# A change to a kernel

A Trainium2 kernel in raw Bass. Each change is traced through the code before it is run; then its result is given, and at the end why.

## The inputs

The reference program's inputs, by name, type and shape:

~~~text
L0_attn_hidden_states: float32 [32, 256, 128]
L0_attn_rel_pos: float32 [1]
L0_attn_Wq: float32 [128, 128]
L0_attn_Wk: float32 [128, 128]
L0_attn_Wv: float32 [128, 128]
L0_attn_Wo: float32 [128, 128]
L0_ffn_w_router: float32 [16, 128]
L0_ffn_gate_up_proj: float32 [16, 128, 512]
L0_ffn_down_proj: float32 [16, 256, 128]
L0_ffn_w_gate: float32 [256, 128]
L0_ffn_w_up: float32 [256, 128]
L0_ffn_w_down: float32 [128, 256]
L1_attn_Wq: float32 [128, 128]
L1_attn_bq: float32 [128]
L1_attn_Wk: float32 [128, 128]
L1_attn_bk: float32 [128]
L1_attn_Wv: float32 [128, 128]
L1_attn_bv: float32 [128]
L1_attn_Wo: float32 [128, 128]
L1_attn_bo: float32 [128]
L1_ffn_attention_mask: float32 [4, 1, 512, 512]
L1_ffn_position_ids: int32 [4, 512]
L1_ffn_router_w: float32 [128, 1]
L1_ffn_router_b: float32 [1]
L1_ffn_wq: float32 [128, 128]
L1_ffn_wk: float32 [128, 128]
L1_ffn_wv: float32 [128, 128]
L1_ffn_wo: float32 [128, 128]
L1_ffn_w1: float32 [128, 512]
L1_ffn_w2: float32 [512, 128]
L1_ffn_ln1: float32 [128]
L1_ffn_ln2: float32 [128]
~~~

## The kernel

This version passes the check below. Parts that the changes do not touch are left out, as marked.

~~~python
from contextlib import ExitStack
import numpy as np
import concourse.bass as bass
from concourse import mybir
F32 = mybir.dt.float32
BF16 = mybir.dt.bfloat16
I32 = mybir.dt.int32
U32 = mybir.dt.uint32
ALU = mybir.AluOpType
ACT = mybir.ActivationFunctionType
AX = mybir.AxisListType
P = 128
B, S, D = 32, 256, 128
TPS = S // P
NT = B * TPS
# ... lines 16 to 26 left out
EARLY = B - 4
# ... lines 28 to 35 left out
def pipeline(engine, steps, n, first, turns=2):
# ... lines 37 to 48 left out
    for it in range(n, n + 1 + max(lag for _, lag in steps)):
# ... lines 50 to 72 left out
def retention_phase(nc, w, keep):
    with Memory(nc) as m:
        x_sb, h2_all, h2T_all, logits_all = keep["x"], keep["h2"], keep["h2T"], keep["logits"]
        ident = keep["ident"]
# ... lines 77 to 164 left out
        FIRST_LOADS = ((ident, "ident"), (wq, "r_wq"), (wk, "r_wk"), (wv, "r_wv"), (q_scale, "q_scale"), (k_decay, "k_decay"))
# ... lines 166 to 170 left out
        def _(sp):
# ... lines 172 to 192 left out
        def _(pool):
# ... lines 194 to 234 left out
        def _(dve):
# ... lines 236 to 313 left out
        def _(act):
# ... lines 315 to 365 left out
        def _(pe):
            pe.wait_ge(loaded, LOADED)
            def transpose_h(s, p, r):
# ... lines 369 to 371 left out
                for t in range(TPS):
                    ins = nc.tensor.transpose(ps_turns[:, 0, t * P:(t + 1) * P], h[:, p, t], ident[:])
# ... lines 374 to 426 left out
            def transpose_h2(s, p, r):
# ... lines 428 to 430 left out
                for t in range(TPS):
                    ins = nc.tensor.transpose(ps_tail[:, t * P:(t + 1) * P], h2[:, p, t], ident[:])
# ... lines 433 to 441 left out
def constants():
# ... lines 443 to 452 left out
    return {"decay": f(decay), "q_decay": f(q_decay), "k_decay": f(k_decay), "own_head": f(own), "q_scale": f(q_scale),
            "ident": f(np.eye(P))}
# ... lines 455 to 471 left out
def mixture_phase(nc, w, keep, block, holder):
    with Memory(nc, holder) as m:
        x_sb, h2_all, h2T_all, logits = keep["x"], keep["h2"], keep["h2T"], keep["logits"]
        ident, w_up = keep["ident"], keep["expert_up"]
        sorted_in, y_rows, ids = keep["sorted_in"], keep["y_rows"], keep["ids"]
        tables_of = keep["tables"]
        before, rank, tile_no = tables_of["before"], tables_of["rank"], tables_of["tile_no"]
# ... lines 479 to 508 left out
        bank = [banks[:, i] for i in range(8)]
# ... lines 510 to 543 left out
        def _(sp):
            sp.dma_start(w_down[:], w["ed"]).then_inc(down_loaded, 16)
            for name, to in keep["late"].items():
# ... lines 547 to 560 left out
            sp.wait_ge(late_loaded, 16 * len(keep["late"]))
        @block.gpsimd
        def _(pool):
# ... lines 564 to 587 left out
        def _(dve):
# ... lines 589 to 593 left out
            late = slice(EARLY * TPS, NT)
            LATE_TILES = NT - EARLY * TPS
            over_experts = lambda a: a[:, late].unsqueeze(2).to_broadcast([P, LATE_TILES, NE])
            over_tiles = lambda a: a[:].unsqueeze(1).to_broadcast([P, LATE_TILES, NE])
            nc.vector.tensor_reduce(best[:, late], logits[:, late], AX.X, ALU.max).then_inc(best_done, 1)
            dve.wait_ge(best_done, 1)
            chained(nc.vector.tensor_tensor(work[:, late], logits[:, late], over_experts(best), ALU.is_equal))
            chained(nc.vector.tensor_tensor(work[:, late], work[:, late], over_tiles(rank), ALU.mult))
            chained(nc.vector.tensor_reduce(first[:, late], work[:, late], AX.X, ALU.max))
            nc.vector.tensor_tensor(chosen[:, late], over_tiles(rank), over_experts(first),
# ... lines 604 to 683 left out
        def _(act):
# ... lines 685 to 715 left out
        def _(pe):
# ... lines 717 to 756 left out
            def read_experts(first):
                pairs = range(first, min(first + RING, NX // PAIR))
                _, values = nc.values_load_multi_w_load_instructions(
# ... lines 760 to 769 left out
            def transpose_xe(t, p, r):
                after(pe, xe_loaded[p], 16 * (r + 1))
                after(pe, xeT_copied, t - 1)
                for j in range(PAIR):
                    ins = nc.tensor.transpose(bank[6 + p % 2][:, j * P:(j + 1) * P], xe[:, p, j, 0:D], ident[:])
# ... lines 775 to 782 left out
            def transpose_hidden(t, p, r):
# ... lines 784 to 787 left out
                for j in range(PAIR):
                    for f in range(EB):
                        ins = nc.tensor.transpose(bank[4][:, (j * EB + f) * P:(j * EB + f + 1) * P],
                                                  hidden_e[:, p % 2, j, f * P:(f + 1) * P], ident[:])
# ... lines 792 to 819 left out
UNIT = 4
# ... lines 821 to 828 left out
SLOT_OF = {(kind, j): slot for kind, j, _, slot in UNITS}
# ... lines 830 to 833 left out
def attention_phase(nc, w, keep, out, block, holder):
    with Memory(nc, holder) as m:
        x_sb, given = keep["x"], keep["h2"]
        ident = keep["ident"]
        y_loaded = keep["y_loaded"]
        late = keep["late"]
        wq, wk, wv, wo = late["a_wq"], late["a_wk"], late["a_wv"], late["a_wo"]
        bq, bk, bv, bo, router = late["a_bq"], late["a_bk"], late["a_bv"], late["a_bo"], late["d_rw"]
# ... lines 842 to 859 left out
        part_dram = nc.dram_tensor("part_dram", (2, HALVES, SLOTS, AD, HH, S), BF16, kind="Internal").ap()
# ... lines 861 to 882 left out
        slots = [m.psum(f"a_slot{i}", [P, UNIT, S]) for i in range(3)]
# ... lines 884 to 908 left out
        m_filled = m.sem("a_m_filled")
        m_read = m.sem("a_m_read")
# ... lines 911 to 941 left out
        def _(sp):
# ... lines 943 to 955 left out
            def store_parts(s, p, r):
                slots = lambda half, first, end: part_dram[p, half, first:end].rearrange("a d h s -> (d h) a s")
                rows = lambda half: part[half * HH * AD:(half + 1) * HH * AD, p].rearrange("r w a s -> r (w a) s")
                after(sp, part_step, 8 * s + 4)
                for half in range(HALVES):
                    after(sp, filled[p][half], twice(8 * FILLS, r))
                    sp.dma_start(slots(half, 2 * PARTS, SLOTS), rows(half)[:, PARTS:2 * PARTS - 1]
                                 ).then_inc(part_stored[p][half], 16)
                after(sp, part_step, 8 * (s + 1))
                for half in range(HALVES):
                    sp.dma_start(slots(half, 0, 2 * PARTS), rows(half)).then_inc(part_stored[p][half], 16)
# ... lines 967 to 996 left out
        def _(pool):
# ... lines 998 to 1089 left out
        def _(dve):
# ... lines 1091 to 1093 left out
            nc.vector.tensor_copy(ident_b[:], ident[:])
# ... lines 1095 to 1123 left out
            def maximum(j):
                half, t, g = j // 4, j % 4 // 2, j % 2
                def step(s, p, r):
# ... lines 1127 to 1129 left out
                    nc.vector.tensor_reduce(neg_max[:, p, half, t, g * UNIT:(g + 1) * UNIT], slots[SLOT_OF["m", j]][:],
# ... lines 1131 to 1147 left out
                                        ).then_inc(y_added, 1)
            def y_is_added(s, p, r):
                after(dve, y_added, s + 1)
            def stats3_of(s, p, r):
                for t in range(TPS):
                    nc.vector.bn_stats(stats3[:, p, t], x_sb[:, s * TPS + t, :]).then_inc(stats3_part, 1)
            def settle3(s, p, r):
                after(dve, stats3_part, TPS * (s + 1))
            def moments3(s, p, r):
                for t in range(TPS):
                    ins = nc.vector.bn_aggr(mv3[:, p, t], stats3[:, p, t])
                ins.then_inc(stats3_done, 1)
            def add_up(s, p, r):
                after(dve, product_done, s + 1)
                nc.vector.tensor_reduce(w_tok[:, bass.ds(s * TPS, TPS)], product[:, p], AX.X, ALU.add).then_inc(w_done, 1)
            pipeline(dve, [(given_added, 0), (maximum(0), 4), (add_up, 9), (add_y, 7), (maximum(1), 4),
                           (maximum(2), 4), (moments3, 8), (stats_of, 0), (y_is_added, 7), (maximum(3), 4),
                           (normalise, 6), (maximum(4), 4), (moments, 1), (stats3_of, 7), (maximum(5), 4),
                           (settle3, 7), (maximum(6), 4), (settle, 0), (moments_early, 0), (maximum(7), 4),
                           (preset_v_pad, 2)], B, B)
        @block.scalar
        def _(act):
            act.wait_ge(y_loaded[0], 16)
            act.wait_ge(weights_ready, 1)
            nc.scalar.preload_act_table(ACT.Exp)
            def copy_hT(s, p, r):
                after(act, hT_done, s + 1)
                after(act, v_done, s - 1)
                nc.scalar.copy(hT[:, p], ps_misc[:, 0:S]).then_inc(hT_copied, 1)
            def copy_v(s, p, r):
                after(act, v_done, s + 1)
                after(act, v_padded, s - 1)
                nc.scalar.copy(v_tok[:, p], ps_misc[:, 0:S].rearrange("p (t d) -> p t d", t=TPS)).then_inc(v_copied, 1)
            def norm(s, p, r):
                after(act, shift_done, s + 1)
                after(act, hT_done, s - 1)
                for t in range(TPS):
                    ins = nc.scalar.activation(h[:, p, t], x_sb[:, s * TPS + t, :], ACT.Identity,
                                               bias=shift[:, p, t:t + 1], scale=rstd[:, p, t:t + 1])
                ins.then_inc(h_done, 1)
            def copy_qk(s, p, r):
                after(act, qk_done, s + 1)
                after(act, part_step, 8 * (s - 1))
                nc.scalar.activation(qk[:, p, 0], ps_misc[:, 0:S], ACT.Identity, bias=bq_scaled[:], scale=SCALE)
                nc.scalar.activation(qk[:, p, 1], ps_misc[:, S:], ACT.Identity, bias=bk[:]).then_inc(qk_copied, 1)
            def copy_maxT(half):
                def step(s, p, r):
                    after(act, maxT_done, HALVES * s + half + 1)
                    after(act, max_in[1 - p][half], 16 * (r + p))
                    nc.scalar.copy(max_T[:, half], ps_misc[:].bitcast(BF16)[0:PARTS * HH, 0:S]).then_inc(maxT_copied, 1)
                return step
            def exponential(j):
                def step(s, p, r):
                    after(act, e_filled, M_UNITS * s + j + 1)
                    after(act, o_done, AG * s + j // 2 - 1)
                    nc.scalar.activation(pT[:, j % PT_RING], slots[SLOT_OF["e", j]][:], ACT.Exp).then_inc(e_read, 1)
                return step
            def copy_o(half):
                def step(s, p, r):
                    after(act, o_done, AG * s + 2 * half + 2)
                    after(act, otok_done, s)
                    nc.scalar.copy(oT_pad[:, half], ps_o[:, half]).then_inc(o_copied, 1)
                return step
            def copy_oT(s, p, r):
                after(act, oT_done, s + 1)
                after(act, y_done, s - 1)
                nc.scalar.copy(oT[:, p], ps_misc[:, 0:S]).then_inc(oT_copied, 1)
            def norm3(s, p, r):
                after(act, shift3_done, s + 1)
                for t in range(TPS):
                    ins = nc.scalar.activation(given[:, s * TPS + t, 0:D], x_sb[:, s * TPS + t, :], ACT.Identity,
                                               bias=shift3[:, p, t:t + 1], scale=rstd3[:, p, t:t + 1])
                ins.then_inc(h3_done, 1)
            pipeline(act, [(copy_qk, 1), (exponential(4), 4), (copy_maxT(0), 3), (copy_o(0), 4),
                           (exponential(5), 4), (exponential(6), 4), (copy_v, 1), (exponential(7), 4),
                           (copy_oT, 5), (exponential(0), 3), (norm, 0), (copy_maxT(1), 3), (exponential(1), 3),
                           (copy_o(1), 4), (copy_hT, 0), (exponential(2), 3), (exponential(3), 3),
                           (norm3, 6)], B, B)
        @block.tensor
        def _(pe):
# ... lines 1228 to 1233 stand in the diff
                found = set()
                for back in range(1, 2 * M_UNITS + 1):
                    other, i, other_lag, other_slot = UNITS[(at - back) % (2 * M_UNITS)]
                    if other_slot != slot or other in found or found and not isinstance(s, int):
                        continue
                    found.add(other)
                    s_other = s + lag - other_lag - (1 if back > at else 0)
                    after_most(pe, m_read if other == "m" else e_read, M_UNITS * s_other + i + 1, ALL_M)
# ... lines 1242 to 1247 stand in the diff
                    for q in range(UNIT):
                        head = g * UNIT + q
                        ins = nc.tensor.matmul(slots[SLOT_OF["m", j]][:, q],
                                               q_stack[0:QK_ROWS, p, half, head, t * P:(t + 1) * P],
                                               k_stack[0:QK_ROWS, p, half, head], start=True, stop=True)
                    ins.then_inc(m_filled, 1)
                return step
            def for_exponential(j):
                half, g, t = j // 4, j % 4 // 2, j % 2
                def step(s, p, r):
                    if j == 0 and isinstance(s, int) and s == 0:
                        pe.wait_ge(ones_in, 16 * 2 * HALVES)
                    if j % 4 == 0:
                        after(pe, max_in[p][half], 16 * (r + 1))
                    free_slot("e", j, s)
                    for q in range(UNIT):
                        head = g * UNIT + q
                        ins = nc.tensor.matmul(slots[SLOT_OF["e", j]][:, q],
                                               k_stack[0:EXP_ROWS, p, half, head, t * P:(t + 1) * P],
                                               q_stack[0:EXP_ROWS, p, half, head], start=True, stop=True)
                    ins.then_inc(e_filled, 1)
                return step
            def values(g):
                def step(s, p, r):
                    if g == 0:
                        after(pe, v_padded, s + 1)
                    if g % 2 == 0:
                        after(pe, o_copied, HALVES * s + g // 2)
                    after(pe, e_read, M_UNITS * s + 2 * g + 2)
                    for t in range(TPS):
                        for q in range(UNIT):
                            ins = nc.tensor.matmul(ps_o[q * APAD:(q + 1) * APAD, g // 2], v_pad[:, p, t, g * UNIT + q],
                                                   pT[:, (2 * g + t) % PT_RING, q], start=g % 2 == 0 and t == 0,
                                                   stop=g % 2 == 1 and t == TPS - 1, skip_group_check=True)
                    ins.then_inc(o_done, 1)
                return step
            TURNS = (("v", 2, v_copied, 1, 0), ("oT", 6, oT_copied, 1, 0), ("y", 6, y_added, 1, 0),
                     ("max1", 4, maxT_copied, 2, 1), ("hT", 1, hT_copied, 1, 0), ("token", 5, otok_copied, 1, 0),
                     ("qk", 1, qk_copied, 1, 0), ("max0", 3, maxT_copied, 2, 0))
            def misc_free(name, s):
                at = [turn[0] for turn in TURNS].index(name)
                lag = TURNS[at][1]
                for n, (_, other_lag, read, per, which) in enumerate(TURNS):
                    if isinstance(s, int) or n == (at - 1) % len(TURNS):
                        other = s + lag - other_lag - (1 if n >= at else 0)
                        if isinstance(s, int):
                            if other < 0:
                                continue
                            other = min(other, B - 1)
                        after(pe, read, per * other + which + 1)
            def transpose_h(s, p, r):
                after(pe, h_done, s + 1)
                misc_free("hT", s)
                for t in range(TPS):
                    ins = nc.tensor.transpose(ps_misc[:, t * P:(t + 1) * P], h[:, p, t], ident[:])
                ins.then_inc(hT_done, 1)
            def transpose_max(half):
                def step(s, p, r):
                    after(pe, max_step, 8 * s + 4 * half + 4)
                    misc_free(f"max{half}", s)
                    for t in range(TPS):
                        ins = nc.tensor.transpose(ps_misc[:].bitcast(BF16)[0:PARTS * HH, t * P:(t + 1) * P],
                                                  max_part[:, half, t].rearrange("p a h -> p (a h)"), ident_b[:])
                    ins.then_inc(maxT_done, 1)
                return step
            def by_token(s, p, r):
                after(pe, o_copied, HALVES * (s + 1))
                misc_free("token", s)
                for t in range(TPS):
                    for half in range(HALVES):
                        n = t * HALVES + half
# ... lines 1319 to 1324 stand in the diff
                nc.tensor.matmul(ps_misc[:, S:], wk[:], hT[:, p], start=True, stop=True).then_inc(qk_done, 1)
            def project_v(s, p, r):
                after(pe, hT_copied, s + 1)
                misc_free("v", s)
                for t in range(TPS):
                    ins = nc.tensor.matmul(ps_misc[:, t * D:(t + 1) * D], hT[:, p, t * P:(t + 1) * P], wv[:],
                                           start=True, stop=True)
                ins.then_inc(v_done, 1)
            def transpose_o(s, p, r):
                after(pe, otok_copied, s + 1)
                misc_free("oT", s)
                for t in range(TPS):
                    ins = nc.tensor.transpose(ps_misc[:, t * P:(t + 1) * P],
                                              o_tok[:, p, t], ident[:])
                ins.then_inc(oT_done, 1)
            def output(s, p, r):
                after(pe, oT_copied, s + 1)
                misc_free("y", s)
                for t in range(TPS):
                    ins = nc.tensor.matmul(ps_misc[:, t * D:(t + 1) * D], oT[:, p, t * P:(t + 1) * P], wo[:],
                                           start=True, stop=True)
                ins.then_inc(y_done, 1)
            pipeline(pe, [(for_exponential(6), 5), (project_v, 2), (for_maximum(7), 4), (for_exponential(7), 5),
                          (values(2), 5), (for_maximum(0), 3), (transpose_o, 6), (for_exponential(0), 4),
                          (for_maximum(1), 3), (output, 6), (for_exponential(1), 4), (for_maximum(2), 3),
                          (transpose_max(1), 4), (values(3), 5), (transpose_h, 1), (for_exponential(2), 4),
                          (for_maximum(3), 3), (for_exponential(3), 4), (by_token, 5), (values(0), 4),
                          (for_maximum(4), 3), (project_qk, 1), (for_maximum(5), 3), (for_exponential(4), 4),
                          (for_maximum(6), 3), (transpose_max(0), 3), (values(1), 4),
                          (for_exponential(5), 4)], B, B)
def by_half(weight):
    return np.ascontiguousarray(weight.reshape(-1, HALVES, HH, AD).transpose(0, 1, 3, 2).reshape(-1, D))
def by_pair(rows):
    return np.ascontiguousarray(rows.reshape(HALVES, 2, UNIT, AD, -1).transpose(0, 2, 1, 3, 4).reshape(D, -1))
SEL = S // 8
GB = P // SEL
G = B // GB
HG = 4
QUADS = D // SEL
HQ = SEL // AD
UNITS_D = 2 * QUADS
FF = 512
FB = FF // P
LATE = {"a_wq": [P, D], "a_wk": [P, D], "a_wv": [P, D], "a_wo": [P, D], "a_bq": [P, 1], "a_bk": [P, 1], "a_bv": [P, D],
        "a_bo": [P, D], "d_rw": [P, D], "d_rb": [P, 1], "d_wqkv": [P, 3 * D], "d_wo": [P, D],
        "d_ln1": [P, 1], "d_ln2": [P, 1], "d_own_k": [P, HQ], "d_own_v": [P, HQ], "d_pick": [B, GB, G],
        "d_row": [P, G], "d_row_ids": [P, G], "d_real": [P, 1], "d_inv": [P, AD // 2], "d_column": [P, TPS]}
IDS = 4
RMS_EPS = 1e-6
TWO_PI = 2 * np.pi
C1 = 6.28125
C2 = float(np.float32(np.round((TWO_PI - C1) * 2.0 ** 21) / 2.0 ** 21))
C3 = float(TWO_PI - C1 - C2)
ROUND = 1.5 * 2.0 ** 23
LOWEST = -3.0e38
UNREAL = -3.3e38
def routed_phase(nc, w, keep, out):
    with Memory(nc) as m:
        x_sb, table, w_tok = keep["x"], keep["h2"], keep["w_tok"]
        ident = keep["ident"]
        WT = D + 1
        t = keep["late"]
        w1 = m.sbuf("d_w1", [P, FF])
        w2 = m.sbuf("d_w2", [P, FB, D])
        pos_i = m.sbuf("d_pos_i", [P, NT], I32)
        half_pow = m.sbuf("d_half_pow", [P, HG])
        ones_b = m.sbuf("d_ones_b", [B, P], BF16)
        w_row = m.sbuf("d_w_row", [B, S])
        top = m.sbuf("d_top", [B, SEL])
        top_u = m.sbuf("d_top_u", [B, SEL], U32)
        top_i = m.sbuf("d_top_i", [B, SEL])
        coef_row = m.sbuf("d_coef_row", [B, SEL])
        spread_i = m.sbuf("d_spread_i", [B, B, SEL], BF16)
        row_f = m.sbuf("d_row_f", [P, G])
        rows = m.sbuf("d_rows", [P, G], I32)
        row_ids_f = m.sbuf("d_row_ids_f", [P, G])
        rows_ids = m.sbuf("d_rows_ids", [P, G], I32)
        w_sel = m.sbuf("d_w_sel", [P, G])
        coef = m.sbuf("d_coef", [P, G])
        one_hot = m.sbuf("d_one_hot", [P, TPS, B * SEL])
# ... lines 1405 to 1503 left out
        def _(sp):
# ... lines 1505 to 1509 left out
        def _(pool):
# ... lines 1511 to 1538 left out
        def _(dve):
# ... lines 1540 to 1555 left out
            for half in range(2):
                v.tensor_tensor(spread_i[:, some_b[half]], top_i[:].unsqueeze(1).to_broadcast([B, B // 2, SEL]),
                                ident[0:B, some_b[half]].unsqueeze(2).to_broadcast([B, B // 2, SEL]), ALU.mult
# ... lines 1559 to 1707 left out
        def _(act):
# ... lines 1709 to 1828 left out
        def _(pe):
            for c in range(TPS):
                ins = nc.tensor.transpose(ps[0:B, 0, c * P:(c + 1) * P], w_tok[:].rearrange("p (b c) -> p b c", c=TPS)[:, :, c],
                                          ident[:])
# ... lines 1833 to 1846 left out
            def transpose_xn(n, value):
                bank = T2_BANK[n % 2] if n >= 2 else 2 + n
                pe.wait_ge(xn_done, n + 1)
                for i in range(HG):
                    ins = nc.tensor.transpose(ps[:, bank, i * P:(i + 1) * P], value[:, n % 2 * HG + i], ident[:])
                ins.then_inc(xnT_done, 1)
            def project_qk(half):
                pe.wait_ge(xnT_copied, half + 1)
                pe.wait_ge(h_copied, half + 1)
                for i in range(HG):
                    ins = nc.tensor.matmul(ps[:, 4 + 2 * half + i // 2, i % 2 * 2 * D:(i % 2 + 1) * 2 * D],
                                           xnT[:, half * HG + i], t["d_wqkv"][:, 0:2 * D], start=True, stop=True)
                ins.then_inc(qk_done, 1)
            def transpose_mask(n):
                pe.wait_ge(clamped, n // 2 + 1)
                for i in range(2):
                    for c in range(TPS):
                        ins = nc.tensor.transpose(ps[:, (0, 1, 6, 7)[n], (i * TPS + c) * P:(i * TPS + c + 1) * P],
                                                  mask_rows[:, 2 * n + i, c * P:(c + 1) * P], ident[:])
# ... lines 1866 to 1877 left out
            def transpose_qk(half):
                pe.wait_ge(roped, half + 1)
                after(pe, k_ready, half)
                for which in range(2):
                    for i in range(HG):
                        ins = nc.tensor.transpose(ps[:, 2 + which, i * P:(i + 1) * P],
                                                  qk[:, i, which * AH:(which + 1) * AH].rearrange("p h e -> p (h e)"), ident[:])
# ... lines 1885 to 1899 left out
            def project_v(g):
# ... lines 1901 to 1906 left out
                for b in range(GB):
                    for h in range(HQ):
                        ins = nc.tensor.matmul(ps[h * SEL:(h + 1) * SEL, V_BANK[g], b * D:(b + 1) * D],
                                               xnT[:, g, b * SEL:(b + 1) * SEL], t["d_wqkv"][:, 2 * D:3 * D],
                                               start=True, stop=True)
                ins.then_inc(v_done, 1)
            def transpose_prob(u):
                pe.wait_ge(exp_done, u + 1)
                for i in range(HG):
                    ins = nc.tensor.transpose(ps[:, BANK[u], i * P:(i + 1) * P],
                                              prob[:, u, i].rearrange("p h j -> p (h j)"), ident[:])
# ... lines 1918 to 1932 left out
            def transpose_o(half):
                pe.wait_ge(normed, QUADS * (half + 1))
                for i in range(HG):
                    ins = nc.tensor.transpose(ps[:, OT_BANK[half], i * P:(i + 1) * P],
                                              o_tok[:, half * HG + i].rearrange("p a n -> p (a n)"), ident[:])
# ... lines 1938 to 2057 left out
def two_layers(nc, w, out):
    with Memory(nc) as m:
        internal = lambda name, rows, width: nc.dram_tensor(name, (rows, width), F32, kind="Internal").ap()
        keep = {"x": m.sbuf("x", [P, NT, D]), "h2": m.sbuf("h2", [P, NT, W]), "ident": m.sbuf("ident", [P, P]),
# ... lines 2062 to 2064 left out
        keep["late"] = {name: m.sbuf(name, shape) for name, shape in LATE.items()}
        early = Memory(nc).__enter__()
        keep.update(h2T=early.sbuf("h2T", [P, B * S]), ids=early.sbuf("ids", [P, NX + NT]), logits=early.sbuf("logits", [P, NT, NE]),
                    expert_up=early.sbuf("expert_up", [P, NE, 2 * EF]), best=early.sbuf("best", [P, NT]),
                    first=early.sbuf("first", [P, NT]), work=early.sbuf("work", [P, NT, NE]),
                    chosen=early.sbuf("chosen", [P, NT, NE], BF16),
                    tables={"rank": early.sbuf("rank", [P, NE]), "before": early.sbuf("before", [P, P]),
                            "tile_no": early.sbuf("tile_no", [1, NX]),
# ... lines 2073 to 2082 left out
def layouts(inputs):
# ... lines 2084 to 2088 left out
    w = {**constants(), **constants2(), **constants4(),
# ... lines 2090 to 2099 left out
         "d_wqkv": np.concatenate([f1["wq"], f1["wk"], f1["wv"]], 1), "d_wo": f1["wo"],
# ... lines 2101 to 2117 left out
~~~

## The check

Each version is built for the chip and then run in the instruction-level simulator with its race detector on. The run must end, and the outputs must be finite and agree with the reference within bounds. A version can fail by a data race, a semaphore race, a deadlock, NaN or inf, wrong values, a read of memory that it has not written, or a refusal by the build. The simulator fills memory that was never written with NaN and refuses most reads of bytes that still belong to an earlier tile.

## Change 1, to the kernel above

~~~diff
--- before.py
+++ after.py
@@ -1228,6 +1228,11 @@
             pe.wait_ge(y_loaded[0], 16)
             nc.tensor.matmul(ps_misc[:, 0:D], bv[:], wo[:], start=True, stop=True).then_inc(bias_sum, 1)
             pe.wait_ge(weights_ready, 1)
+            EARLY_PRODUCTS, FIRST_SCORES = 5, 7
+            def keep_warm(times):
+                for _ in range(times):
+                    nc.tensor.matmul(slots[2][:, 0], ident[:], late["d_wqkv"][:, 0:S], start=True, stop=True)
+            keep_warm(EARLY_PRODUCTS)
             def free_slot(kind, j, s):
                 at = [unit[:2] for unit in UNITS].index((kind, j))
                 lag, slot = UNITS[at][2:]
@@ -1242,6 +1247,8 @@
             def for_maximum(j):
                 half, t, g = j // 4, j % 4 // 2, j % 2
                 def step(s, p, r):
+                    if j == 0 and s == 0:
+                        keep_warm(FIRST_SCORES)
                     if j % 4 == 0:
                         after(pe, filled[p][half], 16 * FILLS * (r + 1))
                     free_slot("m", j, s)
@@ -1319,6 +1326,8 @@
                         ins = nc.tensor.transpose(ps_misc[:, n * P:(n + 1) * P], oT_pad[:, half, t * P:(t + 1) * P], ident[:])
                 ins.then_inc(otok_done, 1)
             def project_qk(s, p, r):
+                if s < 2:
+                    keep_warm(1)
                 after(pe, hT_copied, s + 1)
                 misc_free("qk", s)
                 nc.tensor.matmul(ps_misc[:, 0:S], wq[:], hT[:, p], start=True, stop=True)
~~~

### Trace

1. Diff, in order.
 - Hunk 1, after `pe.wait_ge(weights_ready, 1)`: defines `EARLY_PRODUCTS, FIRST_SCORES = 5, 7` and `keep_warm`, which issues matmuls of `ident` [128,128] by `late["d_wqkv"][:, 0:S]` [128,256] into `slots[2][:, 0]`, then calls it 5 times. No semaphore.
 - Hunk 2, `for_maximum`: 7 more at j = 0, s = 0, before the `filled` wait and `free_slot`.
 - Hunk 3, `project_qk`: one more when s < 2, before `hT_copied`.

2. Operands. `LATE` gives `"d_wqkv": [P, 3 * D]`, 384 columns, so 0:256 is in bounds. `LATE` carries no dtype argument and its neighbour `wo` is multiplied in the same way; `ident` is the operand of transposes of fp32 `h`. K = 128, M = 128, N = 256. The output `slots[2][:, 0]` is 256 fp32 = 1 KiB per partition, the shape `for_maximum` already writes through `slots[SLOT_OF["m", j]][:, q]`. A slot is 4 x 256 x 4 = 4 KiB, two banks, so column block 0 fits one bank. PE reading SBUF and writing PSUM is legal.

3. Who writes `d_wqkv` before the first read? The mixture's sync queue loads `keep["late"].items()` and ends with `sp.wait_ge(late_loaded, 16 * len(keep["late"]))`, which covers every entry, `d_wqkv` included; `layouts` supplies it under that name. PE waits `y_loaded[0]` and already reads `bv` and `wo`, entries of the same dictionary under the same count. The line that issues the `y_loaded` load is left out, but the existing product needs `bv` and `wo` loaded by the time PE has passed `y_loaded[0]`. Not read unwritten.

4. Could another engine rewrite `d_wqkv` meanwhile? The printed uses are reads: `t["d_wqkv"][:, 0:2 * D]` and `[:, 2 * D:3 * D]` in the routed phase. The attention Pool body is left out; no printed line writes the weight.

5. Is `slots[2]` still being read by the mixture phase when the first five products land? The block is passed in, so a barrier is not visible. PE has passed `y_loaded[0]` and `weights_ready`. Expert outputs must leave PSUM before their rows can be stored and gathered, so the y wait plausibly stands behind those copies. The first `ps_misc` product is likewise at this point. The printed lines show no outstanding reader of these banks.

6. When does the guard in `project_qk` fire? The pipeline list has `(project_qk, 1)`: s = 0 at trip 1, s = 1 at trip 2. `for_maximum(0)` has lag 3, `for_maximum(7)` lag 4, all exponentials 4 or 5. So through trip 2 no score has been written in any slot, and neither `maximum` on DVE (lag 4) nor `exponential` on ACT (lag 3 and 4, behind `e_filled`) has anything to read.

7. Trip 3: before `for_maximum(0)` in list order come `for_exponential(6)`, `project_v`, `for_maximum(7)`, `for_exponential(7)` and `values(2)`. Of these only `project_v` is active, with s = 1, writing `ps_misc`. The seven products then hit `slots[2]`, still free of scores. The first real unit in slot 2 follows on the same queue. The Trainium skill's TensorE page says matmuls start and complete in program order, so the write-after-write is ordered.

8. Could a dummy value survive into a score? Each real score uses `start=True, stop=True`, which overwrites its columns, and each unit writes all four q blocks before `m_filled` or `e_filled`. The Trainium skill's PSUM page says `first_mm` clears bits of the bank, not data; a dummy start could only disturb an open accumulation group there. `values` accumulates in `ps_o`, a separate tensor, and has not begun by trip 3. Nothing leaks.

9. Middle trip, s = 16: `s == 0` and `s < 2` are both false, so nothing is added. Trip 32+: the same. Is s an integer? `pipeline(pe, ..., B, B)` passes first = n = 32, and the printed static loop starts at n. The loop before it is left out; equal bounds suggest no register-driven body. `for_exponential` tests `isinstance(s, int)` first while the new guards do not, so a register value would be the weak point. No printed line shows one reaching here.

10. Semaphore counts: the dummies increment nothing, so `m_filled`, `qk_done` and the rest keep their values. No new wait, hence no new cycle.

11. The riskiest access is the early write of `slots[2]`; lag 3 on the first score, with waits on `y_loaded[0]` and `weights_ready`, closes it within this phase. What remains is unseen: an earlier PSUM reader, a hidden writer of `d_wqkv`, or a non-integer s. Forecast: the version should pass.

Verdict before the run: it passes the check (chance of passing: 82 in 100).

### Result

The version passed the check.

## Why change 1 passed

A near version failed with a data race:

~~~text
PsumBankConflict: PSUM bank conflict (core 0): PE WRITE(a_slot2) and the earlier DVE READ(a_slot2) both use PSUM bank 4, partitions 0-31, and nothing orders them: the earlier instruction is DVE instruction #760 and engine PE is only synchronized with DVE instructions through #756.
Prior Instruction I-11837 : DVE TensorReduce wait:S[a_m_filled]>=4 out=[dt.float32@a_neg_max_set+12:[[64, 128], [1, 4]]] in=[dt.float32@a_slot2_set:[[1024, 128], [256, 4], [1, 256]]] op=AluOpType.max axis=AxisListType.X negate=True  update:S[a_m_read]++1
[cut]
~~~

From that version to this one:

~~~diff
--- before.py
+++ after.py
@@ -1327,5 +1327,5 @@
                 ins.then_inc(otok_done, 1)
             def project_qk(s, p, r):
-                if s < 3:
+                if s < 2:
                     keep_warm(1)
                 after(pe, hT_copied, s + 1)
~~~

The place most easily broken is `if s < 2: keep_warm(1)` in `project_qk`, which writes `slots[2]` without a `free_slot` wait. `project_qk` has lag 1, so s = 0 and 1 fall in trips 1 and 2. The first score, `for_maximum(0)`, has lag 3, so no score sits in any slot yet and DVE has none to read.

The near version's `s < 3` adds s = 2, in trip 3. In PE's list for that trip, `for_maximum(0)` to `for_maximum(4)` stand before `project_qk`. The message names a `TensorReduce` on `a_slot2` waiting for `a_m_filled` >= 4, which is `maximum(3)` for s = 0. PE's write met that read in bank 4, with PE synchronized only through DVE #756 while the read is #760. The ordering wait, on `m_read` inside `free_slot`, is not in `keep_warm`.

The rule is in the message and the Trainium skill's PSUM page: two engines on one bank and quadrant need an order.

The seven products of `for_maximum(0)` at s = 0 also precede every score. Later scores overwrite them on the same queue with `start=True`.

The trace in hindsight. The forecast was right. Step 6 decided it, by setting lag 1 under `s < 2` against lag 3 of the first score; step 7 did the same for the seven products. Step 1's "calls it 5 times" is loose, since hunk 1 makes one call, `keep_warm(EARLY_PRODUCTS)`, which issues five matmuls. The trace did not work out that s = 2 would already collide.

Step 5 rested on left-out lines ("plausibly") about the mixture phase's PSUM readers, step 3 on the unseen issue of the `y_loaded` load, and step 9 on the left-out loop with "equal bounds suggest". The pass settles these three for the built program in the simulator; no chip run is shown.

To carry over. When unsynchronized filler matmuls write a shared PSUM buffer, turn each guard on s into a pipeline trip with its lag, and check that by trip, and within one trip by list order, the filler stands before the buffer's first real fill; one more trip can place them behind a live reader.
